# A change to a kernel

A Trainium2 kernel in raw Bass. Each change is traced through the code before it is run; then its result is given, and at the end why.

## The inputs

From the reference program:

~~~python
kernel_name = 'mk_perceiver_d1_seqx_r2_97bf9a'
~~~

The reference program's inputs, by name, type and shape:

~~~text
x: float32 [4, 128, 512]
ctx_1024: float32 [4, 2048, 512]
fside_BxS2_0: float32 [4, 2048]
mask_BxS2_bk0: bool [4, 2048]
L0_xattn_Wq_w: float32 [512, 512]
L0_xattn_Wq_b: float32 [512]
L0_xattn_Wkv_w: float32 [1024, 512]
L0_xattn_Wkv_b: float32 [1024]
L0_xattn_out_w: float32 [512, 512]
L0_xattn_out_b: float32 [512]
L0_attn_Wq: float32 [512, 512]
L0_attn_bq: float32 [512]
L0_attn_Wk: float32 [512, 512]
L0_attn_bk: float32 [512]
L0_attn_Wv: float32 [512, 512]
L0_attn_bv: float32 [512]
L0_attn_Wo: float32 [512, 512]
L0_attn_bo: float32 [512]
L0_ffn_gate_w: float32 [512, 8]
L0_ffn_w1: float32 [8, 512, 2048]
L0_ffn_w2: float32 [8, 2048, 512]
~~~

## The kernel

This version passes the check below. Parts that the changes do not touch are left out, as marked.

~~~python
from contextlib import ExitStack
import concourse.bass as bass
from concourse import mybir
ALU = mybir.AluOpType
ACT = mybir.ActivationFunctionType
AX = mybir.AxisListType
F32 = mybir.dt.float32
F32R = mybir.dt.float32r
BF16 = mybir.dt.bfloat16
I32 = mybir.dt.int32
U8 = mybir.dt.uint8
P = 128
B, T, D = 4, 128, 512
SK = 2048
H, DH = 16, 32
KC = D // P
NCH = SK // P
NJ = B * NCH
STRIPS = P // DH
E, F = 8, 2048
CAP = 2 * T // E
FC = F // P
NQ = F // D
SLOTS = 4
HV = DH + 1
MASKED = 1.0e30
EPS_LN = 1e-5
LO, HI = 1e-7, 1.0 - 1e-7
SCALE = DH ** -0.5
def decoder_layer(nc, x, ctx_t, key_bias, key_mask, wq, bq, wk, bk, wv, bv, wo, bo,
                  sq, sbq, sk, sbk, sv, sbv, so, sbo, gate, w1, w2, out):
    with ExitStack() as ctx:
        def sb(name, shape, dt=F32):
            return ctx.enter_context(nc.sbuf_tensor(name, shape, dt))
        def sem(name):
            return ctx.enter_context(nc.semaphore(name))
        att_w = sb("att_w", [P, 8, KC, D])
        wq_s, wk_s, wv_s, wo_s, sq_s, sk_s, sv_s, so_s = (att_w[:, i] for i in range(8))
        w_hi = sb("w_hi", [P, SLOTS, KC, D], F32R)
        w_lo = sb("w_lo", [P, SLOTS, KC, D], F32R)
        x_s = sb("x_s", [P, B, D])
        norm = sb("norm", [P, B, D])
        gcol = sb("gcol", [P, E])
        qk = sb("qk", [P, 2, B, KC, T])
        qt, kt2 = qk[:, 0], qk[:, 1]
        state = sb("state", [P, B, H, HV])
        run_max = sb("run_max", [P, B, H])
        cols = sb("cols", [P, 4, KC])
        gate_s = sb("gate_s", [P, KC, E])
        ident = sb("ident", [P, P])
# ... lines 51 to 58 left out
        stats = sb("stats", [P, B, 6])
        aggr = sb("aggr", [P, B, 2])
        rstd = sb("rstd", [P, B])
        minus_half = sb("minus_half", [P, B])
        mask_s = sb("mask_s", [NJ, P], U8)
        kb_s = sb("kb_s", [NJ, P])
        kb_m = sb("kb_m", [NJ, P])
        kb_3 = sb("kb_3", [NJ, 3, P], BF16)
        idx = sb("idx", [NJ, 8])
        tri = sb("tri", [NJ, NJ])
        slots = sb("slots", [NJ, NJ + 1])
        pick = sb("pick", [NJ, NJ + 1])
        table = sb("table", [1, 2 * (NJ + 1) + 1], I32)
        gsm = sb("gsm", [P, 4, B * E])
        gred = sb("gred", [P, 4, B])
# ... lines 74 to 76 left out
        attention = ExitStack()
        def early(name, shape, dt=F32):
            return attention.enter_context(nc.sbuf_tensor(name, shape, dt))
        tr = early("tr", [P, KC, B * T])
        big_a = early("big_a", [P, H, P])
        big_b = early("big_b", [P, H, P])
        ctx_s = early("ctx_s", [P, KC, P])
        kt_s = early("kt_s", [P, KC, P])
        q_now = early("q_now", [P, KC, T])
        v_s = early("v_s", [P, B, H, HV])
        bv_b = early("bv_b", [P, D])
        bo_b = early("bo_b", [P, D])
        sbv_b = early("sbv_b", [P, D])
        sbo_b = early("sbo_b", [P, D])
        attention.close()
        x_now = sb("x_now", [P, KC, P])
        xin_hi = sb("xin_hi", [P, KC, P], F32R)
# ... lines 94 to 110 left out
        ps = ctx.enter_context(nc.psum_tensor("ps", [P, 4, 512], F32))
        pk = ctx.enter_context(nc.psum_tensor("pk", [P, 512], F32))
        pv = ctx.enter_context(nc.psum_tensor("pv", [P, 512], F32))
        po = ctx.enter_context(nc.psum_tensor("po", [P, 2, 512], F32))
        banks = [ps[:, 0], ps[:, 1], ps[:, 2], ps[:, 3], pk[:], pv[:], po[:, 0], po[:, 1]]
        rows3 = nc.dram_tensor("rows3", [NJ, 3, P], BF16, kind="Internal").ap()
        in_mask, in_x, in_kv, in_q, in_o, in_s, in_gate, in_cols = (sem(f"in_{n}") for n in (
            "mask", "x", "kv", "q", "o", "s", "gate", "cols"))
        rows_out = sem("rows_out")
        consts = sem("consts")
        act_ok = sem("act_ok"); place_mm = sem("place_mm"); place_ok = sem("place_ok")
# ... lines 122 to 127 left out
        var_ok = sem("var_ok"); rstd_ok = sem("rstd_ok")
        dchain = sem("dchain"); pchain = sem("pchain")
        normed = [sem(f"normed{i}") for i in range(5)]
        tr_mm = [sem(f"tr_mm{i}") for i in range(5)]
        tr_dve = [sem(f"tr_dve{i}") for i in range(5)]
        tr_act = [sem(f"tr_act{i}") for i in range(5)]
        q_mm = sem("q_mm"); q_out = sem("q_out")
        o_mm = sem("o_mm"); o_out = sem("o_out")
        q2_mm = sem("q2_mm"); k2_mm = sem("k2_mm"); v2_mm = sem("v2_mm")
        q2_act = sem("q2_act"); q2_out = sem("q2_out"); k2_out = sem("k2_out"); v2_out = sem("v2_out")
        s2_mm = sem("s2_mm"); s2_clamped = sem("s2_clamped"); e2_ok = sem("e2_ok"); pv2_mm = sem("pv2_mm"); pv2_out = sem("pv2_out")
        o2_mm = sem("o2_mm"); o2_out = sem("o2_out")
        g_mm = sem("g_mm"); g_sub = sem("g_sub"); g_exp = sem("g_exp"); g_ok = sem("g_ok"); pt_g = sem("pt_g")
# ... lines 141 to 143 left out
        raw_in = [sem(f"raw_in{i}") for i in range(2 * NQ)]
        hi_ok = sem("hi_ok"); lo_ok = sem("lo_ok")
        tile_mm = sem("tile_mm")
        x_now_ok = sem("x_now_ok"); xin_staged = sem("xin_staged"); back_staged = sem("back_staged")
        gelu_ok = sem("gelu_ok"); ht_mm = sem("ht_mm"); ht_hi_ok = sem("ht_hi_ok"); ht_lo_ok = sem("ht_lo_ok")
        y_ok = sem("y_ok"); y_hi_ok = sem("y_hi_ok"); y_lo_ok = sem("y_lo_ok"); sc_mm = sem("sc_mm")
        rounded_ok = sem("rounded_ok"); res_ok = sem("res_ok"); stored = sem("stored")
        def chunk_j(eng, t):
            return eng.value_load(table[0:1, bass.ds(t, 1)], min_val=0, max_val=NJ - 1)
        def chunk_b(eng, t):
            return eng.value_load(table[0:1, bass.ds(t + (NJ + 1), 1)], min_val=0, max_val=B - 1)
        def last_chunk(eng):
            eng.wait_ge(table_ok, 2)
            return eng.value_load(table[0:1, 2 * (NJ + 1):2 * (NJ + 1) + 1], min_val=B - 1, max_val=NJ - 1)
        def w_tile(e, i):
            if i < NQ:
                w = w1[bass.ds(e, 1), :, i * D:(i + 1) * D]
            else:
                w = w2[bass.ds(e, 1), (i - NQ) * D:(i - NQ + 1) * D, :]
            return w.rearrange("a (k p) n -> p (a k) n", p=P)
        def prime(eng, *sems):
            for s in sems:
                eng.sem_inc(s, 1)
        block = ctx.enter_context(nc.Block())
        @block.sync
        def _(sp):
            sp.dma_start(mask_s[:], key_mask).then_inc(in_mask, 16)
            sp.dma_start(kb_s[:], key_bias).then_inc(in_mask, 16)
            sp.dma_start(x_s[:], x.rearrange("b t d -> t b d")).then_inc(in_x, 16)
            sp.dma_start(wq_s, wq.rearrange("(k p) n -> p k n", p=P)).then_inc(in_q, 16)
            sp.dma_start(wk_s, wk.rearrange("(k p) n -> p k n", p=P)).then_inc(in_kv, 16)
            sp.dma_start(wv_s, wv.rearrange("(k p) n -> p k n", p=P)).then_inc(in_kv, 16)
            for i, v in enumerate((bq, bk, sbq, sbk)):
                sp.dma_start(cols[:, i, :], v).then_inc(in_cols, 16)
            sp.dma_start(bv_b[:], bv.partition_broadcast(P)).then_inc(in_cols, 16)
            sp.wait_ge(rows_ok, 1)
            sp.dma_start(rows3, kb_3[:]).then_inc(rows_out, 16)
            last = last_chunk(sp)
            sp.wait_ge(rows_out, 16)
            sp.wait_ge(consts, 6)
            with sp.Fori(0, last + 1) as t:
                j = chunk_j(sp, t)
                sp.wait_ge(v_mm, t + 1)
                sp.dma_start(ctx_s[:], ctx_t[bass.ds(j, 1)].rearrange("a p k n -> (a p) k n")).then_inc(ctx_in, 16)
                sp.wait_ge(s_mm, t + 1)
                sp.dma_start(bias3[0:3, :], rows3[bass.ds(j, 1)].rearrange("a r n -> (a r) n")).then_inc(bias_in, 16)
            for used, tiles in ((o_mm, range(0, 4)), (v2_mm, range(4, 7)), (o2_mm, range(7, 8))):
                sp.wait_ge(used, B)
                for i in tiles:
                    sp.dma_start(att_w[:, i], w_tile(0, i)).then_inc(raw_in[i], 16)
            with sp.Fori(1, E) as e:
                for i in range(2 * NQ):
                    sp.wait_ge(lo_ok, e * 8 + (i - 7))
                    sp.dma_start(att_w[:, i], w_tile(e, i)).then_inc(raw_in[i], 16)
            for b in range(B):
                sp.wait_ge(res_ok, b + 1)
                sp.dma_start(out[b], x_s[:, b]).then_inc(stored, 16)
            sp.wait_ge(stored, 16 * B)
        @block.gpsimd
        def _(pool):
            g = nc.gpsimd
            def inverse_roots(i):
                pool.wait_ge(var_ok, i + 1)
                g.tensor_tensor(rstd[:], rstd[:], minus_half[:], ALU.pow).then_inc(rstd_ok, 1)
            g.memset(ident[:], 0.0).then_inc(pchain, 1)
            g.memset(minus_half[:], -0.5).then_inc(pchain, 1)
            g.memset(tri[:], 1.0).then_inc(pchain, 1)
# ... lines 211 to 233 left out
                pool.wait_ge(s_mm, t + 1)
                g.tensor_copy(q_now[:], qt[:, bass.ds(b, 1)].rearrange("p a k n -> p (a k) n")).then_inc(q_staged, 1)
            inverse_roots(1)
            for i in range(SLOTS):
                pool.wait_ge(raw_in[i], 16)
                g.tensor_copy(w_hi[:, i], att_w[:, i]).then_inc(hi_ok, 1)
                pool.wait_ge(hi_ok, i + 1)
                g.tensor_tensor(w_lo[:, i], att_w[:, i], w_hi[:, i], ALU.subtract).then_inc(lo_ok, 1)
            inverse_roots(2)
            def stage(e):
                if isinstance(e, int):
# ... lines 245 to 262 left out
        def _(act):
            a = nc.scalar
            prime(act, pt_act)
            def transposed(i):
                for c in (1, 3):
                    act.wait_ge(tr_mm[i], c + 1)
                    a.copy(tr[:, c], ps[:, c]).then_inc(tr_act[i], 1)
            def k_evacuate(t):
                act.wait_ge(k_mm, t + 1)
                for c in range(KC):
                    ins = a.activation(kt_s[:, c], pk[:, c * P:(c + 1) * P], ACT.Identity, bias=cols[:, 1, c:c + 1])
                ins.then_inc(k_out, 1)
            def softmax_chunk(t, more):
                act.wait_ge(negm_ok, 2 * t + 2)
                act.wait_ge(summed, t + 1)
                a.activation(alpha[:], mdiff[:], ACT.Exp).then_inc(alpha_ok, 1)
                for c in range(STRIPS):
                    for g in range(KC):
                        h = c * KC + g
                        ins = a.activation(big_a[:, h], ps[:, c, g * P:(g + 1) * P], ACT.Exp, bias=negm[:, h:h + 1])
                    ins.then_inc(p_ok, 1)
                if more:
                    k_evacuate(t + 1)
                act.wait_ge(pt_mm, 4 * t + 4)
                a.copy(big_b[:, 3 * KC:4 * KC].rearrange("p h k -> p (h k)"), ps[:, 3]).then_inc(pt_act, 1)
            transposed(0)
            last = last_chunk(act)
            act.wait_ge(in_q, 16)
            act.dma_start(wo_s, wo.rearrange("(k p) n -> p k n", p=P)).then_inc(in_o, 16)
            act.dma_start(bo_b[:], bo.partition_broadcast(P)).then_inc(in_o, 16)
            for w, s in ((sq, sq_s), (sk, sk_s), (sv, sv_s), (so, so_s)):
                act.dma_start(s, w.rearrange("(k p) n -> p k n", p=P)).then_inc(in_s, 16)
            act.dma_start(sbv_b[:], sbv.partition_broadcast(P)).then_inc(in_s, 16)
            act.dma_start(sbo_b[:], sbo.partition_broadcast(P)).then_inc(in_s, 16)
            act.dma_start(gate_s[:], gate.rearrange("(k p) e -> p k e", p=P)).then_inc(in_gate, 16)
            act.wait_ge(in_cols, 80)
            k_evacuate(0)
            with act.Fori(0, last) as t:
                softmax_chunk(t, True)
            softmax_chunk(last, False)
            transposed(1)
            transposed(2)
            for c in range(KC):
                act.wait_ge(q2_mm, c + 1)
                a.activation(qt[:, :, c], ps[:, c].rearrange("p (b t) -> p b t", b=B), ACT.Identity,
                             bias=cols[:, 2, c:c + 1]).then_inc(q2_act, 1)
            for c in range(KC):
                act.wait_ge(k2_mm, c + 1)
                a.activation(kt2[:, :, c], banks[4 + c].rearrange("p (b t) -> p b t", b=B), ACT.Identity,
                             bias=cols[:, 3, c:c + 1]).then_inc(q2_act, 1)
            for u in range(2 * B):
                half = big_a if u % 2 == 0 else big_b
                act.wait_ge(s2_clamped, u + 1)
                a.activation(half[:, 8:16], half[:, 0:8], ACT.Exp).then_inc(e2_ok, 1)
            transposed(3)
            transposed(4)
            act.wait_ge(g_sub, 1)
            a.activation(gsm[:, 2], gsm[:, 1], ACT.Exp).then_inc(g_exp, 1)
            for i in range(4):
# ... lines 322 to 334 left out
            def transposed_hi(e, q):
                act.wait_ge(ht_mm, e * 4 + (q + 1))
                a.copy(ht_hi[:, q * 4:q * 4 + 4].rearrange("p c n -> p (c n)"), po[:, 1]).then_inc(ht_hi_ok, 1)
# ... lines 338 to 362 left out
        def _(dve):
# ... lines 364 to 366 left out
            def link(ins):
                ins.then_inc(dchain, 1)
                links[0] += 1
                dve.wait_ge(dchain, links[0])
            def layer_norm(i):
                for b in range(B):
                    ins = v.bn_stats(stats[:, b], x_s[:, b])
                link(ins)
                for b in range(B):
                    ins = v.bn_aggr(aggr[:, b], stats[:, b])
                link(ins)
                v.tensor_scalar(rstd[:], aggr[:, :, 1], EPS_LN, None, ALU.add).then_inc(var_ok, 1)
                ln_count[0] += 1
                dve.wait_ge(rstd_ok, ln_count[0])
                for b in range(B):
                    v.tensor_scalar(norm[:, b], x_s[:, b], aggr[:, b, 0:1], rstd[:, b:b + 1],
                                    ALU.subtract, ALU.mult).then_inc(normed[i], 1)
            def transposed(i):
                for c in (0, 2):
                    dve.wait_ge(tr_mm[i], c + 1)
                    v.tensor_copy(tr[:, c], ps[:, c]).then_inc(tr_dve[i], 1)
            def heads(ap):
                return ap.rearrange("p (g j d) -> p j g d", j=STRIPS, d=DH)
            prime(dve, summed, pt_dve)
# ... lines 391 to 411 left out
            v.tensor_copy(table[:, 0:n_at], pv[0:1, 0:n_at]).then_inc(table_ok, 1)
            v.tensor_scalar(table[:, n_at:n_at + 1], pv[0:1, n_at:n_at + 1], -1.0, None, ALU.add).then_inc(table_ok, 1)
            dve.wait_ge(in_x, 16)
            layer_norm(0)
            transposed(0)
            dve.wait_ge(in_cols, 80)
            for c in range(KC):
                dve.wait_ge(q_mm, c + 1)
                v.tensor_scalar(qt[:, :, c], ps[:, c].rearrange("p (b t) -> p b t", b=B), cols[:, 0, c:c + 1],
                                SCALE, ALU.add, ALU.mult).then_inc(q_out, 1)
            def v_evacuate(t):
                dve.wait_ge(v_mm, t + 2)
                v.tensor_tensor(v_s[:, 0].rearrange("p (j g) d -> p j g d", j=STRIPS)[:, :, :, 0:DH],
                                heads(pv[:]), heads(bv_b[:]), ALU.add).then_inc(v_out, 1)
# ... lines 426 to 462 left out
                v.tensor_tensor(heads(norm[:, b]), state[:, b].rearrange("p (j g) d -> p j g d", j=STRIPS)[:, :, :, 0:DH],
                                norm_c[:, b].rearrange("p (j g) -> p j g", j=STRIPS).unsqueeze(3).broadcast_to([P, STRIPS, KC, DH]),
                                ALU.mult).then_inc(normed[1], 1)
            dve.wait_ge(in_o, 32)
            for b in range(B):
                ins = v.tensor_tensor(x_s[:, b], x_s[:, b], bo_b[:], ALU.add)
            link(ins)
            transposed(1)
            for b in range(B):
                dve.wait_ge(o_mm, b + 1)
                ins = v.tensor_tensor(x_s[:, b], x_s[:, b], ps[:, b], ALU.add)
                ins.then_inc(o_out, 1)
            dve.wait_ge(o_out, B)
            layer_norm(2)
            transposed(2)
            for c in range(KC):
                dve.wait_ge(q2_act, c + 1)
                link(v.tensor_scalar(qt[:, :, c], qt[:, :, c], SCALE, LO, ALU.mult, ALU.max))
                v.tensor_scalar(qt[:, :, c], qt[:, :, c], HI, None, ALU.min).then_inc(q2_out, 1)
            for c in range(KC):
                dve.wait_ge(q2_act, KC + c + 1)
                v.tensor_scalar(kt2[:, :, c], kt2[:, :, c], LO, HI, ALU.max, ALU.min).then_inc(k2_out, 1)
            dve.wait_ge(in_s, 96)
            for b in range(B):
                dve.wait_ge(v2_mm, b + 1)
                dst = v_s[:, b].rearrange("p (j g) d -> p j g d", j=STRIPS)[:, :, :, 0:DH]
                link(v.tensor_tensor(dst, heads(ps[:, b]), heads(sbv_b[:]), ALU.add))
                v.tensor_scalar(dst, dst, LO, HI, ALU.max, ALU.min).then_inc(v2_out, 1)
            def clamp_scores(u):
                half = big_a if u % 2 == 0 else big_b
                dve.wait_ge(s2_mm, u + 1)
                v.tensor_scalar(half[:, 0:8].rearrange("p h k -> p (h k)"),
                                ps[:, 2 * (u % 2):2 * (u % 2) + 2].rearrange("p c n -> p (c n)"),
                                LO, HI, ALU.max, ALU.min).then_inc(s2_clamped, 1)
# ... lines 497 to 508 left out
                if c == 1:
                    dve.wait_ge(pv2_out, u + 1)
                    v.tensor_scalar(norm[:, b], norm[:, b], LO, HI, ALU.max, ALU.min).then_inc(normed[3], 1)
            clamp_scores(0)
            for u in range(2 * B):
                if u + 1 < 2 * B:
                    clamp_scores(u + 1)
                normalise(u)
            transposed(3)
            for b in range(B):
                dve.wait_ge(o2_mm, b + 1)
                link(v.tensor_tensor(norm[:, b], ps[:, b], sbo_b[:], ALU.add))
                link(v.tensor_scalar(norm[:, b], norm[:, b], LO, HI, ALU.max, ALU.min))
                ins = v.tensor_tensor(x_s[:, b], x_s[:, b], norm[:, b], ALU.add)
            link(ins)
            layer_norm(4)
            transposed(4)
            def by_batch(i):
                return gsm[:, i].rearrange("p (b e) -> p b e", b=B)
            def wide(i):
                return gred[:, i].unsqueeze(2).broadcast_to([P, B, E])
            g_psum = pk[:, 0:B * E].rearrange("p (b e) -> p b e", b=B)
            dve.wait_ge(g_mm, 1)
            link(v.tensor_reduce(gred[:, 0], g_psum, AX.X, ALU.max))
            v.tensor_tensor(by_batch(1), g_psum, wide(0), ALU.subtract).then_inc(g_sub, 1)
            dve.wait_ge(g_exp, 1)
# ... lines 535 to 600 left out
        def _(pe):
# ... lines 602 to 613 left out
                ins = mm(pv[:], ctx_s[:, k], wv_s[:, k], start=k == 0, stop=k == KC - 1, skip_group_check=True)
                if k == KC - 1:
                    ins.then_inc(v_mm, 1)
            def transpose_all(i):
                pe.wait_ge(normed[i], B)
                for c in range(KC):
                    for b in range(B):
                        ins = nc.tensor.transpose(ps[:, c, b * T:(b + 1) * T], norm[:, b, c * P:(c + 1) * P], ident[:])
                    ins.then_inc(tr_mm[i], 1)
            def transposed(i):
                pe.wait_ge(tr_dve[i], 2)
                pe.wait_ge(tr_act[i], 2)
            def project_t(w, dst, done):
                for g in range(KC):
                    for k in range(KC):
                        ins = mm(dst[g], w[:, k, g * P:(g + 1) * P], tr[:, k], start=k == 0, stop=k == KC - 1)
                    ins.then_inc(done, 1)
            def project(w, dst, done):
                for b in range(B):
                    for k in range(KC):
                        ins = mm(dst[b], tr[:, k, b * T:(b + 1) * T], w[:, k], start=k == 0, stop=k == KC - 1)
                    ins.then_inc(done, 1)
            prime(pe, v_mm, s_mm)
            pe.wait_ge(consts, 11)
            pe.wait_ge(act_ok, 1)
# ... lines 639 to 641 left out
            mm(pv[0:1, NJ + 1:2 * (NJ + 1)], idx[:, 2:3], pick[:], start=True, stop=True)
            mm(pv[0:1, 2 * (NJ + 1):2 * (NJ + 1) + 1], idx[:, 7:8], idx[:, 5:6], start=True, stop=True).then_inc(table_mm, 1)
            last = last_chunk(pe)
            transpose_all(0)
            transposed(0)
            pe.wait_ge(in_q, 16)
            project_t(wq_s, banks[0:4], q_mm)
            def scores(t):
                pe.wait_ge(bias_in, t * 16 + 16)
                pe.wait_ge(q_staged, t + 1)
# ... lines 652 to 679 left out
            def chunk(t, more):
                scores(t)
                if more:
                    k_project(t + 1)
                for c in range(STRIPS):
                    if more:
                        v_project(t + 1, c)
                    turn_probs(t, c)
                    if c:
                        values(t, c - 1)
                values(t, STRIPS - 1)
# ... lines 691 to 695 left out
            with pe.Fori(0, last) as t:
                chunk(t, True)
            chunk(last, False)
            transpose_all(1)
            transposed(1)
            pe.wait_ge(in_o, 32)
            project(wo_s, banks[0:4], o_mm)
            transpose_all(2)
            transposed(2)
            pe.wait_ge(in_s, 96)
            pe.wait_ge(summed, last + 2)
            project_t(sq_s, banks[0:4], q2_mm)
            project_t(sk_s, banks[4:8], k2_mm)
            pe.wait_ge(q2_act, KC)
            project(sv_s, banks[0:4], v2_mm)
            def scores2(u):
                b, c0 = u // 2, 2 * (u % 2)
                if u == 0:
                    pe.wait_ge(q2_out, KC)
                    pe.wait_ge(k2_out, KC)
                    pe.wait_ge(v2_out, B)
                if u >= 2:
                    pe.wait_ge(s2_clamped, u - 1)
                for g in range(KC):
                    for c in (c0, c0 + 1):
                        r = slice(c * DH, (c + 1) * DH)
                        ins = mm(ps[:, c, g * P:(g + 1) * P], kt2[r, b, g], qt[r, b, g], start=True, stop=True)
                ins.then_inc(s2_mm, 1)
            def values2(u):
                b, c = u // 2, u % 2
                half = big_a if c == 0 else big_b
                pe.wait_ge(e2_ok, u + 1)
                if u >= 2:
                    pe.wait_ge(pv2_out, u - 1)
                for h in range(8):
                    ins = mm(po[:, c, h * HV:(h + 1) * HV], half[:, 8 + h], v_s[:, b, 8 * c + h], start=True, stop=True)
                ins.then_inc(pv2_mm, 1)
            scores2(0)
            for u in range(2 * B):
                if u + 1 < 2 * B:
                    scores2(u + 1)
                values2(u)
            transpose_all(3)
            transposed(3)
            project(so_s, banks[0:4], o2_mm)
            transpose_all(4)
            transposed(4)
            pe.wait_ge(in_gate, 16)
            for b in range(B):
                for k in range(KC):
                    ins = mm(pk[:, b * E:(b + 1) * E], tr[:, k, b * T:(b + 1) * T], gate_s[:, k], start=k == 0, stop=k == KC - 1)
            ins.then_inc(g_mm, 1)
            pe.wait_ge(g_ok, 1)
            nc.tensor.transpose(pv[0:B * E, 0:T], gsm[:, 3], ident[:]).then_inc(pt_g, 1)
            pe.wait_ge(slot_ok, 1)
# ... lines 751 to 820 left out
_INS = ["x", "ctx_t", "key_bias", "key_mask", "wq", "bq", "wk", "bk", "wv", "bv", "wo", "bo",
        "sq", "sbq", "sk", "sbk", "sv", "sbv", "so", "sbo", "gate", "w1", "w2"]
def kernel(**inputs):
# ... lines 824 to 827 left out
    def columns(v):
        return v.reshape(KC, P).T
# ... lines 830 to 847 left out
    for name in _INS:
        v = np.ascontiguousarray(laid[name])
        arrays[f"in_{name}"] = v
        args.append(nc.dram_tensor(f"in_{name}", v.shape, mybir.dt.from_np(v.dtype), kind="ExternalInput").ap())
    args.append(nc.dram_tensor("out", (B, T, D), F32, kind="ExternalOutput").ap())
# ... lines 853 to 856 left out
~~~

## The check

Each version is built for the chip and then run in the instruction-level simulator with its race detector on. The run must end, and the outputs must be finite and agree with the reference within bounds. A version can fail by a data race, a semaphore race, a deadlock, NaN or inf, wrong values, a read of memory that it has not written, or a refusal by the build. The simulator fills memory that was never written with NaN and refuses most reads of bytes that still belong to an earlier tile. The race detector takes semaphore waits and drains, with what follows from them, as order. Queue order serves between TensorE's matmuls and transposes, except in the row-tile case below; on another engine it does not order a compute instruction's write after an earlier compute instruction's read, whatever the distance. It also counts as data races, when nothing orders them, two engines on one PSUM bank and 32-partition quadrant, reads included; two matmuls from different row tiles of one tiling mode into one bank and quadrant; and two Pool instructions in which different Q7 cores both read or both write the same 16 partitions, the cores being counted from each operand's start partition. A wait on an engine's compute instruction covers its earlier compute instructions. Most reads of SBUF or PSUM bytes last written under another tensor's name are refused, padding included.

## Change 1, to the kernel above

~~~diff
--- before.py
+++ after.py
@@ -43,6 +43,7 @@
         gcol = sb("gcol", [P, E])
         qk = sb("qk", [P, 2, B, KC, T])
         qt, kt2 = qk[:, 0], qk[:, 1]
+        tr_gate = qt
         state = sb("state", [P, B, H, HV])
         run_max = sb("run_max", [P, B, H])
         cols = sb("cols", [P, 4, KC])
@@ -60,14 +61,6 @@
         aggr = sb("aggr", [P, B, 2])
         rstd = sb("rstd", [P, B])
         minus_half = sb("minus_half", [P, B])
-        mask_s = sb("mask_s", [NJ, P], U8)
-        kb_s = sb("kb_s", [NJ, P])
-        kb_m = sb("kb_m", [NJ, P])
-        kb_3 = sb("kb_3", [NJ, 3, P], BF16)
-        idx = sb("idx", [NJ, 8])
-        tri = sb("tri", [NJ, NJ])
-        slots = sb("slots", [NJ, NJ + 1])
-        pick = sb("pick", [NJ, NJ + 1])
         table = sb("table", [1, 2 * (NJ + 1) + 1], I32)
         gsm = sb("gsm", [P, 4, B * E])
         gred = sb("gred", [P, 4, B])
@@ -77,17 +70,28 @@
         attention = ExitStack()
         def early(name, shape, dt=F32):
             return attention.enter_context(nc.sbuf_tensor(name, shape, dt))
-        tr = early("tr", [P, KC, B * T])
+        tr_hi = early("tr_hi", [P, KC, B * T], F32R)
+        tr_lo = early("tr_lo", [P, KC, B * T], F32R)
         big_a = early("big_a", [P, H, P])
-        big_b = early("big_b", [P, H, P])
         ctx_s = early("ctx_s", [P, KC, P])
         kt_s = early("kt_s", [P, KC, P])
         q_now = early("q_now", [P, KC, T])
         v_s = early("v_s", [P, B, H, HV])
         bv_b = early("bv_b", [P, D])
         bo_b = early("bo_b", [P, D])
-        sbv_b = early("sbv_b", [P, D])
-        sbo_b = early("sbo_b", [P, D])
+        start = ExitStack()
+        def first(name, shape, dt=F32):
+            return start.enter_context(nc.sbuf_tensor(name, shape, dt))
+        mask_s = first("mask_s", [NJ, P], U8)
+        kb_s = first("kb_s", [NJ, P])
+        kb_m = first("kb_m", [NJ, P])
+        kb_3 = first("kb_3", [NJ, 3, P], BF16)
+        idx = first("idx", [NJ, 8])
+        tri = first("tri", [NJ, NJ])
+        slots = first("slots", [NJ, NJ + 1])
+        pick = first("pick", [NJ, NJ + 1])
+        start.close()
+        big_b = early("big_b", [P, H, P])
         attention.close()
         x_now = sb("x_now", [P, KC, P])
         xin_hi = sb("xin_hi", [P, KC, P], F32R)
@@ -113,9 +117,12 @@
         pv = ctx.enter_context(nc.psum_tensor("pv", [P, 512], F32))
         po = ctx.enter_context(nc.psum_tensor("po", [P, 2, 512], F32))
         banks = [ps[:, 0], ps[:, 1], ps[:, 2], ps[:, 3], pk[:], pv[:], po[:, 0], po[:, 1]]
+        logits = po[:, 1, 8 * HV:8 * HV + B * E]
         rows3 = nc.dram_tensor("rows3", [NJ, 3, P], BF16, kind="Internal").ap()
-        in_mask, in_x, in_kv, in_q, in_o, in_s, in_gate, in_cols = (sem(f"in_{n}") for n in (
-            "mask", "x", "kv", "q", "o", "s", "gate", "cols"))
+        in_mask, in_x, in_kv, in_bo, in_sb, in_gate, in_cols = (sem(f"in_{n}") for n in (
+            "mask", "x", "kv", "bo", "sb", "gate", "cols"))
+        in_wq, in_wo, in_sq, in_sk, in_sv, in_so = (sem(f"in_{n}") for n in ("wq", "wo", "sq", "sk", "sv", "so"))
+        att_hi_ok = sem("att_hi_ok"); att_lo_ok = sem("att_lo_ok")
         rows_out = sem("rows_out")
         consts = sem("consts")
         act_ok = sem("act_ok"); place_mm = sem("place_mm"); place_ok = sem("place_ok")
@@ -129,8 +136,8 @@
         dchain = sem("dchain"); pchain = sem("pchain")
         normed = [sem(f"normed{i}") for i in range(5)]
         tr_mm = [sem(f"tr_mm{i}") for i in range(5)]
-        tr_dve = [sem(f"tr_dve{i}") for i in range(5)]
-        tr_act = [sem(f"tr_act{i}") for i in range(5)]
+        tr_hi_ok = [sem(f"tr_hi_ok{i}") for i in range(5)]
+        tr_lo_ok = [sem(f"tr_lo_ok{i}") for i in range(4)]
         q_mm = sem("q_mm"); q_out = sem("q_out")
         o_mm = sem("o_mm"); o_out = sem("o_out")
         q2_mm = sem("q2_mm"); k2_mm = sem("k2_mm"); v2_mm = sem("v2_mm")
@@ -148,6 +155,13 @@
         gelu_ok = sem("gelu_ok"); ht_mm = sem("ht_mm"); ht_hi_ok = sem("ht_hi_ok"); ht_lo_ok = sem("ht_lo_ok")
         y_ok = sem("y_ok"); y_hi_ok = sem("y_hi_ok"); y_lo_ok = sem("y_lo_ok"); sc_mm = sem("sc_mm")
         rounded_ok = sem("rounded_ok"); res_ok = sem("res_ok"); stored = sem("stored")
+        SPLITS = ((wq_s, 0, in_wq), (wo_s, 2, in_wo), (sq_s, 3, in_sq), (sk_s, 0, in_sk), (sv_s, 1, in_sv), (so_s, 3, in_so))
+        TURN_BANKS = [[4, 5, 6, 7], [4, 5, 6, 7], [4, 5, 6, 7], [4] * 4, [4] * 4]
+        V2_BANKS = [0, 1, 2, 4]
+        def turned(i, b):
+            return banks[TURN_BANKS[i][b]].rearrange("p (k t) -> p k t", k=KC)
+        def of_batch(tensor, b):
+            return tensor[:, :, b * T:(b + 1) * T]
         def chunk_j(eng, t):
             return eng.value_load(table[0:1, bass.ds(t, 1)], min_val=0, max_val=NJ - 1)
         def chunk_b(eng, t):
@@ -170,7 +184,7 @@
             sp.dma_start(mask_s[:], key_mask).then_inc(in_mask, 16)
             sp.dma_start(kb_s[:], key_bias).then_inc(in_mask, 16)
             sp.dma_start(x_s[:], x.rearrange("b t d -> t b d")).then_inc(in_x, 16)
-            sp.dma_start(wq_s, wq.rearrange("(k p) n -> p k n", p=P)).then_inc(in_q, 16)
+            sp.dma_start(wq_s, wq.rearrange("(k p) n -> p k n", p=P)).then_inc(in_wq, 16)
             sp.dma_start(wk_s, wk.rearrange("(k p) n -> p k n", p=P)).then_inc(in_kv, 16)
             sp.dma_start(wv_s, wv.rearrange("(k p) n -> p k n", p=P)).then_inc(in_kv, 16)
             for i, v in enumerate((bq, bk, sbq, sbk)):
@@ -187,10 +201,15 @@
                 sp.dma_start(ctx_s[:], ctx_t[bass.ds(j, 1)].rearrange("a p k n -> (a p) k n")).then_inc(ctx_in, 16)
                 sp.wait_ge(s_mm, t + 1)
                 sp.dma_start(bias3[0:3, :], rows3[bass.ds(j, 1)].rearrange("a r n -> (a r) n")).then_inc(bias_in, 16)
-            for used, tiles in ((o_mm, range(0, 4)), (v2_mm, range(4, 7)), (o2_mm, range(7, 8))):
-                sp.wait_ge(used, B)
-                for i in tiles:
-                    sp.dma_start(att_w[:, i], w_tile(0, i)).then_inc(raw_in[i], 16)
+            sp.wait_ge(v_out, last + 1)
+            sp.dma_start(bv_b[:], sbv.partition_broadcast(P)).then_inc(in_sb, 16)
+            sp.dma_start(bo_b[:], sbo.partition_broadcast(P)).then_inc(in_sb, 16)
+            sp.wait_ge(v_mm, last + 2)
+            sp.wait_ge(att_lo_ok, 5)
+            for i in range(2 * NQ - 1):
+                sp.dma_start(att_w[:, i], w_tile(0, i)).then_inc(raw_in[i], 16)
+            sp.wait_ge(att_lo_ok, 6)
+            sp.dma_start(att_w[:, 7], w_tile(0, 7)).then_inc(raw_in[7], 16)
             with sp.Fori(1, E) as e:
                 for i in range(2 * NQ):
                     sp.wait_ge(lo_ok, e * 8 + (i - 7))
@@ -202,9 +221,10 @@
         @block.gpsimd
         def _(pool):
             g = nc.gpsimd
-            def inverse_roots(i):
-                pool.wait_ge(var_ok, i + 1)
-                g.tensor_tensor(rstd[:], rstd[:], minus_half[:], ALU.pow).then_inc(rstd_ok, 1)
+            def inverse_roots(n):
+                for b in range(B):
+                    pool.wait_ge(var_ok, n * B + b + 1)
+                    g.tensor_tensor(rstd[:, b:b + 1], rstd[:, b:b + 1], minus_half[:, b:b + 1], ALU.pow).then_inc(rstd_ok, 1)
             g.memset(ident[:], 0.0).then_inc(pchain, 1)
             g.memset(minus_half[:], -0.5).then_inc(pchain, 1)
             g.memset(tri[:], 1.0).then_inc(pchain, 1)
@@ -234,11 +254,6 @@
                 pool.wait_ge(s_mm, t + 1)
                 g.tensor_copy(q_now[:], qt[:, bass.ds(b, 1)].rearrange("p a k n -> p (a k) n")).then_inc(q_staged, 1)
             inverse_roots(1)
-            for i in range(SLOTS):
-                pool.wait_ge(raw_in[i], 16)
-                g.tensor_copy(w_hi[:, i], att_w[:, i]).then_inc(hi_ok, 1)
-                pool.wait_ge(hi_ok, i + 1)
-                g.tensor_tensor(w_lo[:, i], att_w[:, i], w_hi[:, i], ALU.subtract).then_inc(lo_ok, 1)
             inverse_roots(2)
             def stage(e):
                 if isinstance(e, int):
@@ -263,10 +278,13 @@
         def _(act):
             a = nc.scalar
             prime(act, pt_act)
-            def transposed(i):
-                for c in (1, 3):
-                    act.wait_ge(tr_mm[i], c + 1)
-                    a.copy(tr[:, c], ps[:, c]).then_inc(tr_act[i], 1)
+            def split_att(n):
+                w, slot, landed = SPLITS[n]
+                act.wait_ge(landed, 16)
+                a.copy(w_hi[:, slot], w).then_inc(att_hi_ok, 1)
+            def transposed(i, b):
+                act.wait_ge(tr_mm[i], b + 1)
+                a.copy(of_batch(tr_hi, b), turned(i, b)).then_inc(tr_hi_ok[i], 1)
             def k_evacuate(t):
                 act.wait_ge(k_mm, t + 1)
                 for c in range(KC):
@@ -285,37 +303,61 @@
                     k_evacuate(t + 1)
                 act.wait_ge(pt_mm, 4 * t + 4)
                 a.copy(big_b[:, 3 * KC:4 * KC].rearrange("p h k -> p (h k)"), ps[:, 3]).then_inc(pt_act, 1)
-            transposed(0)
             last = last_chunk(act)
-            act.wait_ge(in_q, 16)
-            act.dma_start(wo_s, wo.rearrange("(k p) n -> p k n", p=P)).then_inc(in_o, 16)
-            act.dma_start(bo_b[:], bo.partition_broadcast(P)).then_inc(in_o, 16)
-            for w, s in ((sq, sq_s), (sk, sk_s), (sv, sv_s), (so, so_s)):
-                act.dma_start(s, w.rearrange("(k p) n -> p k n", p=P)).then_inc(in_s, 16)
-            act.dma_start(sbv_b[:], sbv.partition_broadcast(P)).then_inc(in_s, 16)
-            act.dma_start(sbo_b[:], sbo.partition_broadcast(P)).then_inc(in_s, 16)
+            split_att(0)
+            act.dma_start(wo_s, wo.rearrange("(k p) n -> p k n", p=P)).then_inc(in_wo, 16)
+            act.dma_start(bo_b[:], bo.partition_broadcast(P)).then_inc(in_bo, 16)
+            for w, s, landed in ((sq, sq_s, in_sq), (sk, sk_s, in_sk), (sv, sv_s, in_sv), (so, so_s, in_so)):
+                act.dma_start(s, w.rearrange("(k p) n -> p k n", p=P)).then_inc(landed, 16)
             act.dma_start(gate_s[:], gate.rearrange("(k p) e -> p k e", p=P)).then_inc(in_gate, 16)
+            for b in range(B):
+                transposed(0, b)
+            split_att(1)
+            split_att(2)
+            act.wait_ge(q_mm, KC)
+            split_att(3)
+            split_att(4)
             act.wait_ge(in_cols, 80)
             k_evacuate(0)
             with act.Fori(0, last) as t:
                 softmax_chunk(t, True)
             softmax_chunk(last, False)
-            transposed(1)
-            transposed(2)
+            for i in (1, 2):
+                for b in range(B):
+                    transposed(i, b)
             for c in range(KC):
                 act.wait_ge(q2_mm, c + 1)
-                a.activation(qt[:, :, c], ps[:, c].rearrange("p (b t) -> p b t", b=B), ACT.Identity,
+                a.activation(qt[:, :, c], banks[4 + c].rearrange("p (b t) -> p b t", b=B), ACT.Identity,
                              bias=cols[:, 2, c:c + 1]).then_inc(q2_act, 1)
+            split_att(5)
             for c in range(KC):
                 act.wait_ge(k2_mm, c + 1)
-                a.activation(kt2[:, :, c], banks[4 + c].rearrange("p (b t) -> p b t", b=B), ACT.Identity,
+                a.activation(kt2[:, :, c], ps[:, c].rearrange("p (b t) -> p b t", b=B), ACT.Identity,
                              bias=cols[:, 3, c:c + 1]).then_inc(q2_act, 1)
-            for u in range(2 * B):
+            def split_first(i, used):
+                act.wait_ge(raw_in[i], 16)
+                act.wait_ge(used, KC)
+                a.copy(w_hi[:, i], att_w[:, i]).then_inc(hi_ok, 1)
+            def exps2(u):
                 half = big_a if u % 2 == 0 else big_b
                 act.wait_ge(s2_clamped, u + 1)
                 a.activation(half[:, 8:16], half[:, 0:8], ACT.Exp).then_inc(e2_ok, 1)
-            transposed(3)
-            transposed(4)
+            def gate_transposed(b):
+                act.wait_ge(tr_mm[4], b + 1)
+                a.copy(tr_gate[:, b], turned(4, b)).then_inc(tr_hi_ok[4], 1)
+            exps2(0)
+            for u in range(2 * B):
+                if u + 1 < 2 * B:
+                    exps2(u + 1)
+                if u >= 2 and u % 2 == 0:
+                    transposed(3, u // 2 - 1)
+                if u >= 3 and u % 2 == 1:
+                    gate_transposed((u - 3) // 2)
+                if u in (1, 3, 5):
+                    split_first(u // 2, (k2_mm, v2_mm, o_mm)[u // 2])
+            transposed(3, B - 1)
+            split_first(3, o2_mm)
+            gate_transposed(B - 1)
             act.wait_ge(g_sub, 1)
             a.activation(gsm[:, 2], gsm[:, 1], ACT.Exp).then_inc(g_exp, 1)
             for i in range(4):
@@ -368,23 +410,22 @@
                 ins.then_inc(dchain, 1)
                 links[0] += 1
                 dve.wait_ge(dchain, links[0])
-            def layer_norm(i):
-                for b in range(B):
-                    ins = v.bn_stats(stats[:, b], x_s[:, b])
-                link(ins)
-                for b in range(B):
-                    ins = v.bn_aggr(aggr[:, b], stats[:, b])
-                link(ins)
-                v.tensor_scalar(rstd[:], aggr[:, :, 1], EPS_LN, None, ALU.add).then_inc(var_ok, 1)
+            def statistics(b):
+                link(v.bn_stats(stats[:, b], x_s[:, b]))
+                link(v.bn_aggr(aggr[:, b], stats[:, b]))
+                v.tensor_scalar(rstd[:, b:b + 1], aggr[:, b, 1:2], EPS_LN, None, ALU.add).then_inc(var_ok, 1)
+            def normed_batch(i, b):
                 ln_count[0] += 1
                 dve.wait_ge(rstd_ok, ln_count[0])
-                for b in range(B):
-                    v.tensor_scalar(norm[:, b], x_s[:, b], aggr[:, b, 0:1], rstd[:, b:b + 1],
-                                    ALU.subtract, ALU.mult).then_inc(normed[i], 1)
-            def transposed(i):
-                for c in (0, 2):
-                    dve.wait_ge(tr_mm[i], c + 1)
-                    v.tensor_copy(tr[:, c], ps[:, c]).then_inc(tr_dve[i], 1)
+                v.tensor_scalar(norm[:, b], x_s[:, b], aggr[:, b, 0:1], rstd[:, b:b + 1],
+                                ALU.subtract, ALU.mult).then_inc(normed[i], 1)
+            def transposed(i, b):
+                dve.wait_ge(tr_hi_ok[i], b + 1)
+                v.tensor_tensor(of_batch(tr_lo, b), turned(i, b), of_batch(tr_hi, b), ALU.subtract).then_inc(tr_lo_ok[i], 1)
+            def split_att(n):
+                w, slot, _ = SPLITS[n]
+                dve.wait_ge(att_hi_ok, n + 1)
+                v.tensor_tensor(w_lo[:, slot], w, w_hi[:, slot], ALU.subtract).then_inc(att_lo_ok, 1)
             def heads(ap):
                 return ap.rearrange("p (g j d) -> p j g d", j=STRIPS, d=DH)
             prime(dve, summed, pt_dve)
@@ -412,13 +453,24 @@
             v.tensor_copy(table[:, 0:n_at], pv[0:1, 0:n_at]).then_inc(table_ok, 1)
             v.tensor_scalar(table[:, n_at:n_at + 1], pv[0:1, n_at:n_at + 1], -1.0, None, ALU.add).then_inc(table_ok, 1)
             dve.wait_ge(in_x, 16)
-            layer_norm(0)
-            transposed(0)
+            for b in range(B):
+                statistics(b)
+            split_att(0)
+            for b in range(B):
+                normed_batch(0, b)
+            for b in range(B):
+                transposed(0, b)
             dve.wait_ge(in_cols, 80)
             for c in range(KC):
                 dve.wait_ge(q_mm, c + 1)
                 v.tensor_scalar(qt[:, :, c], ps[:, c].rearrange("p (b t) -> p b t", b=B), cols[:, 0, c:c + 1],
                                 SCALE, ALU.add, ALU.mult).then_inc(q_out, 1)
+            dve.wait_ge(in_bo, 16)
+            for b in range(B):
+                ins = v.tensor_tensor(x_s[:, b], x_s[:, b], bo_b[:], ALU.add)
+            link(ins)
+            for n in range(1, 5):
+                split_att(n)
             def v_evacuate(t):
                 dve.wait_ge(v_mm, t + 2)
                 v.tensor_tensor(v_s[:, 0].rearrange("p (j g) d -> p j g d", j=STRIPS)[:, :, :, 0:DH],
@@ -463,31 +515,36 @@
                 v.tensor_tensor(heads(norm[:, b]), state[:, b].rearrange("p (j g) d -> p j g d", j=STRIPS)[:, :, :, 0:DH],
                                 norm_c[:, b].rearrange("p (j g) -> p j g", j=STRIPS).unsqueeze(3).broadcast_to([P, STRIPS, KC, DH]),
                                 ALU.mult).then_inc(normed[1], 1)
-            dve.wait_ge(in_o, 32)
-            for b in range(B):
-                ins = v.tensor_tensor(x_s[:, b], x_s[:, b], bo_b[:], ALU.add)
-            link(ins)
-            transposed(1)
-            for b in range(B):
+            for b in range(B):
+                transposed(1, b)
+            def cross_output(b):
                 dve.wait_ge(o_mm, b + 1)
-                ins = v.tensor_tensor(x_s[:, b], x_s[:, b], ps[:, b], ALU.add)
-                ins.then_inc(o_out, 1)
-            dve.wait_ge(o_out, B)
-            layer_norm(2)
-            transposed(2)
+                link(v.tensor_tensor(x_s[:, b], x_s[:, b], ps[:, b], ALU.add))
+                statistics(b)
+            cross_output(0)
+            for b in range(1, B):
+                cross_output(b)
+                normed_batch(2, b - 1)
+            normed_batch(2, B - 1)
+            for b in range(B):
+                transposed(2, b)
+            def values_out(b):
+                dst = v_s[:, b].rearrange("p (j g) d -> p j g d", j=STRIPS)[:, :, :, 0:DH]
+                dve.wait_ge(v2_mm, b + 1)
+                link(v.tensor_tensor(dst, heads(banks[V2_BANKS[b]]), heads(bv_b[:]), ALU.add))
+                v.tensor_scalar(dst, dst, LO, HI, ALU.max, ALU.min).then_inc(v2_out, 1)
+            dve.wait_ge(in_sb, 32)
+            for b in range(B - 1):
+                values_out(b)
             for c in range(KC):
                 dve.wait_ge(q2_act, c + 1)
                 link(v.tensor_scalar(qt[:, :, c], qt[:, :, c], SCALE, LO, ALU.mult, ALU.max))
                 v.tensor_scalar(qt[:, :, c], qt[:, :, c], HI, None, ALU.min).then_inc(q2_out, 1)
+            split_att(5)
             for c in range(KC):
                 dve.wait_ge(q2_act, KC + c + 1)
                 v.tensor_scalar(kt2[:, :, c], kt2[:, :, c], LO, HI, ALU.max, ALU.min).then_inc(k2_out, 1)
-            dve.wait_ge(in_s, 96)
-            for b in range(B):
-                dve.wait_ge(v2_mm, b + 1)
-                dst = v_s[:, b].rearrange("p (j g) d -> p j g d", j=STRIPS)[:, :, :, 0:DH]
-                link(v.tensor_tensor(dst, heads(ps[:, b]), heads(sbv_b[:]), ALU.add))
-                v.tensor_scalar(dst, dst, LO, HI, ALU.max, ALU.min).then_inc(v2_out, 1)
+            values_out(B - 1)
             def clamp_scores(u):
                 half = big_a if u % 2 == 0 else big_b
                 dve.wait_ge(s2_mm, u + 1)
@@ -509,26 +566,37 @@
                 if c == 1:
                     dve.wait_ge(pv2_out, u + 1)
                     v.tensor_scalar(norm[:, b], norm[:, b], LO, HI, ALU.max, ALU.min).then_inc(normed[3], 1)
+            def self_output(b):
+                dve.wait_ge(o2_mm, b + 1)
+                link(v.tensor_tensor(norm[:, b], pv[:], bo_b[:], ALU.add))
+                v.tensor_scalar(norm[:, b], norm[:, b], LO, HI, ALU.max, ALU.min).then_inc(o2_out, 1)
+                dve.wait_ge(o2_out, b + 1)
+                link(v.tensor_tensor(x_s[:, b], x_s[:, b], norm[:, b], ALU.add))
+                statistics(b)
+                normed_batch(4, b)
+            def split_first(i):
+                dve.wait_ge(hi_ok, i + 1)
+                v.tensor_tensor(w_lo[:, i], att_w[:, i], w_hi[:, i], ALU.subtract).then_inc(lo_ok, 1)
             clamp_scores(0)
             for u in range(2 * B):
                 if u + 1 < 2 * B:
                     clamp_scores(u + 1)
+                if u >= 2 and u % 2 == 0:
+                    transposed(3, u // 2 - 1)
                 normalise(u)
-            transposed(3)
-            for b in range(B):
-                dve.wait_ge(o2_mm, b + 1)
-                link(v.tensor_tensor(norm[:, b], ps[:, b], sbo_b[:], ALU.add))
-                link(v.tensor_scalar(norm[:, b], norm[:, b], LO, HI, ALU.max, ALU.min))
-                ins = v.tensor_tensor(x_s[:, b], x_s[:, b], norm[:, b], ALU.add)
-            link(ins)
-            layer_norm(4)
-            transposed(4)
+                if u >= 2 and u % 2 == 0:
+                    self_output(u // 2 - 1)
+                if u in (1, 3, 5):
+                    split_first(u // 2)
+            transposed(3, B - 1)
+            self_output(B - 1)
+            split_first(3)
             def by_batch(i):
                 return gsm[:, i].rearrange("p (b e) -> p b e", b=B)
             def wide(i):
                 return gred[:, i].unsqueeze(2).broadcast_to([P, B, E])
-            g_psum = pk[:, 0:B * E].rearrange("p (b e) -> p b e", b=B)
-            dve.wait_ge(g_mm, 1)
+            g_psum = logits[:].rearrange("p (b e) -> p b e", b=B)
+            dve.wait_ge(g_mm, B)
             link(v.tensor_reduce(gred[:, 0], g_psum, AX.X, ALU.max))
             v.tensor_tensor(by_batch(1), g_psum, wide(0), ALU.subtract).then_inc(g_sub, 1)
             dve.wait_ge(g_exp, 1)
@@ -614,25 +682,24 @@
                 ins = mm(pv[:], ctx_s[:, k], wv_s[:, k], start=k == 0, stop=k == KC - 1, skip_group_check=True)
                 if k == KC - 1:
                     ins.then_inc(v_mm, 1)
-            def transpose_all(i):
-                pe.wait_ge(normed[i], B)
-                for c in range(KC):
-                    for b in range(B):
-                        ins = nc.tensor.transpose(ps[:, c, b * T:(b + 1) * T], norm[:, b, c * P:(c + 1) * P], ident[:])
-                    ins.then_inc(tr_mm[i], 1)
-            def transposed(i):
-                pe.wait_ge(tr_dve[i], 2)
-                pe.wait_ge(tr_act[i], 2)
-            def project_t(w, dst, done):
+            def turn_batch(i, b):
+                pe.wait_ge(normed[i], b + 1)
+                for k in range(KC):
+                    ins = nc.tensor.transpose(turned(i, b)[:, k], norm[:, b, k * P:(k + 1) * P], ident[:])
+                ins.then_inc(tr_mm[i], 1)
+            def product(dst, pairs):
+                for n, (l, r) in enumerate(pairs):
+                    ins = mm(dst, l, r, start=n == 0, stop=n == len(pairs) - 1, skip_group_check=True)
+                return ins
+            def project_t(slot, dst, done):
                 for g in range(KC):
-                    for k in range(KC):
-                        ins = mm(dst[g], w[:, k, g * P:(g + 1) * P], tr[:, k], start=k == 0, stop=k == KC - 1)
-                    ins.then_inc(done, 1)
-            def project(w, dst, done):
-                for b in range(B):
-                    for k in range(KC):
-                        ins = mm(dst[b], tr[:, k, b * T:(b + 1) * T], w[:, k], start=k == 0, stop=k == KC - 1)
-                    ins.then_inc(done, 1)
+                    cols_g = slice(g * P, (g + 1) * P)
+                    product(dst[g], [(w[:, slot, k, cols_g], t[:, k]) for k in range(KC)
+                                     for w, t in ((w_hi, tr_hi), (w_lo, tr_hi), (w_hi, tr_lo))]).then_inc(done, 1)
+            def project(slot, b, dst, done):
+                now = slice(b * T, (b + 1) * T)
+                product(dst, [(t[:, k, now], w[:, slot, k]) for k in range(KC)
+                              for w, t in ((w_hi, tr_hi), (w_lo, tr_hi), (w_hi, tr_lo))]).then_inc(done, 1)
             prime(pe, v_mm, s_mm)
             pe.wait_ge(consts, 11)
             pe.wait_ge(act_ok, 1)
@@ -642,10 +709,11 @@
             mm(pv[0:1, NJ + 1:2 * (NJ + 1)], idx[:, 2:3], pick[:], start=True, stop=True)
             mm(pv[0:1, 2 * (NJ + 1):2 * (NJ + 1) + 1], idx[:, 7:8], idx[:, 5:6], start=True, stop=True).then_inc(table_mm, 1)
             last = last_chunk(pe)
-            transpose_all(0)
-            transposed(0)
-            pe.wait_ge(in_q, 16)
-            project_t(wq_s, banks[0:4], q_mm)
+            for b in range(B):
+                turn_batch(0, b)
+            pe.wait_ge(tr_lo_ok[0], B)
+            pe.wait_ge(att_lo_ok, 1)
+            project_t(0, banks[0:4], q_mm)
             def scores(t):
                 pe.wait_ge(bias_in, t * 16 + 16)
                 pe.wait_ge(q_staged, t + 1)
@@ -696,18 +764,28 @@
             with pe.Fori(0, last) as t:
                 chunk(t, True)
             chunk(last, False)
-            transpose_all(1)
-            transposed(1)
-            pe.wait_ge(in_o, 32)
-            project(wo_s, banks[0:4], o_mm)
-            transpose_all(2)
-            transposed(2)
-            pe.wait_ge(in_s, 96)
-            pe.wait_ge(summed, last + 2)
-            project_t(sq_s, banks[0:4], q2_mm)
-            project_t(sk_s, banks[4:8], k2_mm)
-            pe.wait_ge(q2_act, KC)
-            project(sv_s, banks[0:4], v2_mm)
+            for b in range(B):
+                turn_batch(1, b)
+            for b in range(B):
+                pe.wait_ge(tr_lo_ok[1], b + 1)
+                project(2, b, banks[b], o_mm)
+            pe.wait_ge(att_lo_ok, 5)
+            def values_project(b):
+                pe.wait_ge(tr_lo_ok[2], b + 1)
+                project(1, b, banks[V2_BANKS[b]], v2_mm)
+            turn_batch(2, 0)
+            turn_batch(2, 1)
+            values_project(0)
+            turn_batch(2, 2)
+            values_project(1)
+            turn_batch(2, 3)
+            values_project(2)
+            pe.wait_ge(tr_lo_ok[2], B)
+            project_t(3, banks[4:8], q2_mm)
+            pe.wait_ge(v2_out, B - 1)
+            project_t(0, banks[0:4], k2_mm)
+            pe.wait_ge(q2_act, 1)
+            values_project(3)
             def scores2(u):
                 b, c0 = u // 2, 2 * (u % 2)
                 if u == 0:
@@ -730,21 +808,40 @@
                 for h in range(8):
                     ins = mm(po[:, c, h * HV:(h + 1) * HV], half[:, 8 + h], v_s[:, b, 8 * c + h], start=True, stop=True)
                 ins.then_inc(pv2_mm, 1)
+            def out_project(b):
+                pe.wait_ge(tr_lo_ok[3], b + 1)
+                pe.wait_ge(att_lo_ok, 6)
+                if b:
+                    pe.wait_ge(o2_out, b)
+                project(3, b, pv[:], o2_mm)
+            def turn_gate(b):
+                pe.wait_ge(tr_lo_ok[3], b + 1)
+                turn_batch(4, b)
+            def gate_project(b, u):
+                pe.wait_ge(tr_hi_ok[4], b + 1)
+                pe.wait_ge(pv2_out, u)
+                for k in range(KC):
+                    ins = mm(logits[:, b * E:(b + 1) * E], tr_gate[:, b, k], gate_s[:, k], start=k == 0, stop=k == KC - 1)
+                ins.then_inc(g_mm, 1)
+            pe.wait_ge(in_gate, 16)
             scores2(0)
             for u in range(2 * B):
                 if u + 1 < 2 * B:
                     scores2(u + 1)
+                if u >= 4 and u % 2 == 0:
+                    gate_project(u // 2 - 2, u)
+                if u >= 2 and u % 2 == 0:
+                    turn_batch(3, u // 2 - 1)
                 values2(u)
-            transpose_all(3)
-            transposed(3)
-            project(so_s, banks[0:4], o2_mm)
-            transpose_all(4)
-            transposed(4)
-            pe.wait_ge(in_gate, 16)
-            for b in range(B):
-                for k in range(KC):
-                    ins = mm(pk[:, b * E:(b + 1) * E], tr[:, k, b * T:(b + 1) * T], gate_s[:, k], start=k == 0, stop=k == KC - 1)
-            ins.then_inc(g_mm, 1)
+                if u >= 2 and u % 2 == 0:
+                    out_project(u // 2 - 1)
+                if u >= 3 and u % 2 == 1:
+                    turn_gate((u - 3) // 2)
+            turn_batch(3, B - 1)
+            gate_project(B - 2, 2 * B)
+            out_project(B - 1)
+            turn_gate(B - 1)
+            gate_project(B - 1, 2 * B)
             pe.wait_ge(g_ok, 1)
             nc.tensor.transpose(pv[0:B * E, 0:T], gsm[:, 3], ident[:]).then_inc(pt_g, 1)
             pe.wait_ge(slot_ok, 1)
~~~

### Trace

1. The diff, in order.
- Allocation: `tr_gate = qt` is an alias. `mask_s` to `pick` move into a scope closed before `big_b`. `tr` becomes `tr_hi` and `tr_lo`. `sbv_b` and `sbo_b` go away.
- PSUM and semaphores: `logits` is columns 264 to 295 of bank 7. There are per-weight `in_*`, `att_hi_ok`, `att_lo_ok`, `tr_hi_ok`[5] and `tr_lo_ok`[4], plus `SPLITS`, `TURN_BANKS` and `V2_BANKS`.
- SP: new waits before reloading `bv_b`, `bo_b` and `att_w`.
- Pool: the inverse root runs per batch, and the four first weight splits leave.
- ACT: weight splits, per-batch transposes, gate transposes and `split_first`.
- DVE: per-batch statistics, `tr_lo`, `values_out`, `self_output` and `split_first`.
- PE: per-batch turns, three-term products, and interleaving in the self-attention loop.

2. Does the space grow? Early buffers lose `tr`, `sbv_b` and `sbo_b` (8192+2048+2048 bytes) and gain 16384. The moved constants take about 2.7 KiB, which fits inside the 8192 bytes of `big_b`. The permanent region shrinks, so there is room.

3. Could `big_b` overwrite start-up data still being read? `kb_3` is last read by the DMA counted by `rows_out`. SP waits `rows_out` 16 before it loads `bias3`, `scores` waits `bias_in`, and the printed `big_b` copy waits `pt_mm`. `idx` and `pick` are read before `table_mm`, and `last_chunk(act)` waits `table_ok` 2. This closes for the printed write; `turn_probs` and its DVE evacuations are left out.

4. Weight slots. Slot 0 holds wq, then sk: ACT waits `q_mm` 4 before `split_att(3)`, and DVE follows by `att_hi_ok` 4. Slot 3 holds sq, then so: `split_att(5)` follows four `q2_mm` waits. The expert reuse in `split_first` waits `k2_mm`, `v2_mm`, `o_mm` and `o2_mm`, 4 each, for slots 0 to 3. These match the projections that used those slots.

5. SP reloads. Raw tiles 0 to 6 wait `att_lo_ok` 5, so DVE has read wq, wo, sq, sk and sv; `v_mm` last+2 (prime plus last+1 chunks) covers wk and wv. Tile 7 waits `att_lo_ok` 6. `bv_b` waits `v_out` last+1, and the `bo_b` addition is earlier on DVE and linked. These close.

6. Layer norm. `var_ok` and `rstd_ok` run 1-4, 5-8 and 9-12, agreeing with `n * B + b + 1` and `ln_count`. Can `x_s += bo_b` overtake the `normed_batch(0, b)` reads? DVE queue order is not enough, but DVE waits `tr_hi_ok[0]`, which follows `tr_mm[0]`, which follows `normed[0]`. Closed.

7. Cross-attention tail and banks 0 to 7. `turn_batch(1, b)` reuses banks 4 to 7 after `normed[1]`, an increment made late on DVE. `values_project(0..2)` writes banks 0, 1 and 2 after `normed[2]`, which follows the `cross_output` reads. `project_t(0, banks[0:4])` waits `v2_out` 3. `values_project(3)` writes bank 4 after `q2_act` 1. `scores2(0)` waits `v2_out` 4, so bank 4 has been read by then. Closed.

8. Is `tr_gate` safe on top of `qt`? `gate_transposed(b)` waits `tr_mm[4]` b+1. That PE transpose comes after `scores2(2b)` and `scores2(2b+1)`, the last readers of `qt[:, b]`, and a wait on a PE instruction covers its earlier ones. Closed.

9. Can `logits` collide in bank 7 with `normalise` of odd u? `gate_project(b, u)` waits `pv2_out` u. At u=4 this is normalise(3) finished; normalise(5) cannot start before `values2(5)`, later on PE. Each start flag clears the bank's bits but not its data (the Trainium skill, PSUM page), and the four k matmuls are consecutive, so finished columns survive. Closed.

10. Does the loop deadlock? Take b=0: PE `turn_batch(3, 0)` at u=2 needs normalise(1); ACT `transposed(3, 0)` at u=2 follows `exps2(3)`, which needs `scores2(3)`, already issued at u=2. DVE follows, then `out_project(0)`, `self_output(0)`, `turn_gate(0)` at u=3, ACT `gate_transposed(0)` at u=3, and `gate_project(0, 4)`. Each wait points backwards. The tail also supplies `o2_mm` 4 before `split_first(3, o2_mm)`. No cycle.

11. Bank 4 (`pk`) carries both turns: `TURN_BANKS` rows 3 and 4 are both `[4] * 4`. Writers on PE are turn(3, b) and turn(4, b). Readers are ACT and DVE for turn 3, and ACT alone for turn 4.
- turn(4, b) after turn(3, b): `turn_gate` has `pe.wait_ge(tr_lo_ok[3], b + 1)`, so both reads are done.
- turn(3, 1) at u=4: `gate_project(0, 4)` comes first and waits `tr_hi_ok[4]` 1, so ACT's read of turn(4, 0) is done.
- turn(3, 2) at u=6: `gate_project(1, 6)` comes first and waits `tr_hi_ok[4]` 2. Closed.

12. The last one, turn(3, 3), is outside the loop, and there the order is reversed:
`turn_batch(3, B - 1)`
`gate_project(B - 2, 2 * B)`
At u=7 PE ran `turn_gate(2)`, so turn(4, 2) sits in `pk`. The next PE work is turn(3, 3) into `pk`, whose only wait is `normed[3]` 4. The `tr_hi_ok[4]` 3 wait comes afterwards. Does another path cover ACT's `a.copy(tr_gate[:, b], turned(4, b))` for b=2?

13. `normed[3]` 4 comes from normalise(7), printed as waiting `pv2_out` 8. Its input is `values2(7)`, issued before `turn_gate(2)`; that needs `e2_ok` 8, from `exps2(7)`, run by ACT at its u=6. ACT's `gate_transposed(2)` is at u=7, later. `turn_gate(2)` waits `tr_lo_ok[3]` 3 and `normed[4]` 3, both from work before turn(4, 2) exists. On DVE at u=7 there is no clamp, no `transposed` and no `self_output`. Part of normalise is left out, but its printed increment depends on none of the ACT read in any printed line.

14. So PE can write all 128 partitions of bank 4 while ACT reads the same bank, or before it reads, replacing batch 2's gate input with batch 3's attention output. PE queue order does not bind ACT. The Trainium skill's PSUM page says TensorE writing against a ScalarE read in one bank and quadrant raises a collision and is not arbitrated. normalise(7) may well have finished already, since `turn_gate(2)` waits for the long `self_output(2)` chain on DVE, which precedes normalise(7). The overlap is plausible in time, and the pair is unordered in any case.

15. Remaining tail: `out_project(3)` waits `o2_out` 3 for `pv`; `turn_gate(3)` waits `tr_lo_ok[3]` 4; `g_mm` reaches 4 as DVE waits. These close.

16. Forecast: the unordered PE write of turn(3, 3) into `pk` against ACT's read of turn(4, 2) should be reported as a data race with a bank conflict. Wrong gate values are a possible consequence, ranked below because they depend on timing. No build refusal, hang or unwritten read was found in the printed lines.

Verdict before the run: it fails with a data race (chance of passing: 6 in 100).

### Result

The version failed with a data race.

~~~text
PsumBankConflict: PSUM bank conflict (core 0): Activation READ(pk) and the earlier PE WRITE(pk) both use PSUM bank 4, partitions 0-31, and nothing orders them: the earlier instruction is PE instruction #1284 and engine Activation is only synchronized with PE instructions through #1280.
Prior Instruction I-2244 :  PE Matmult out=[dt.float32@pk_set+384:[[512, 128], [1, 128]]] in=[dt.float32@ident_set:[[128, 128], [1, 128]], dt.float32@norm_set+1920:[[2048, 128], [1, 128]]] start_tensor_calc=True stop_tensor_calc=True is_transpose=True tile_size=(128, 128) tile_position=(0, 0)  update:S[tr_mm3]++1
Current Instruction I-525 : ACT TensorCopy wait:S[tr_mm4]>=3 out=[dt.float32@qk_set+1024:[[4096, 128], [1, 512]]] in=[dt.float32@pk_set:[[512, 128], [1, 512]]]  update:S[tr_hi_ok4]++1
~~~

## Trying a fix

Step 12 found this: PE #1284, update `tr_mm3`, is a transpose of turn(3, 3) into bank 4; ACT I-525, waiting `tr_mm4` 3, is batch 2's `tr_gate` copy. ACT is synchronized only through #1280. The `tr_hi_ok[4]` 3 wait must precede the turn.

~~~diff
--- before.py
+++ after.py
@@ -838,6 +838,6 @@
                 if u >= 3 and u % 2 == 1:
                     turn_gate((u - 3) // 2)
+            gate_project(B - 2, 2 * B)
             turn_batch(3, B - 1)
-            gate_project(B - 2, 2 * B)
             out_project(B - 1)
             turn_gate(B - 1)
~~~

`gate_project(2, 8)` now waits `tr_hi_ok[4]` 3 before turn(3, 3) writes bank 4, the order the loop already uses. Its other wait, `pv2_out` 8, needs only normalise(7), which `normed[3]` 4 follows anyway. ACT's copy needs only `turn_gate(2)`, already issued, so no cycle arises. No space or semaphore count changes. The remaining risk is a later fault in the expert stage, whose left-out lines must agree with the moved weight splits. Chance of passing: 86 in 100.

The patched version passed the check.

The pass confirms the reordering and bears out the forecast; the patched version was not run on a chip. It cures the fault by adopting the loop's order. The last attention turn now waits for ACT's third gate copy. Sending that turn to bank 0 through row 3 of `TURN_BANKS` might also serve, untested. The concern about left-out expert lines did not materialize.

## Why change 1 failed

A TensorE write and a ScalarE read of one bank and quadrant need an order between the engines, by the check's rule and the Trainium skill's PSUM page. Before the change, the turns used `ps`, and `transposed(3)` held PE for both evacuations before `transpose_all(4)`. A chip would be exposed to a collision or to batch 3's data copied as batch 2's gate input (not run).

The trace in hindsight. The trace's forecast was right. Steps 12 and 13 decided it.

Step 14 reasons wrongly where it says "normalise(7) may well have finished already, since `turn_gate(2)` waits for the long `self_output(2)` chain". That chain precedes normalise(7) on DVE, so the increment that releases `turn_gate(2)` comes before normalise(7). The missing order stands without that timing argument.

Step 2's "The permanent region shrinks, so there is room" does not follow: early buffers grow 16384 − 12288 = 4096 bytes, against 2728 moved. The run having started settles the space.

Steps 3 and 13 touched left-out lines and said so. The pass of the patched version supports the closures of steps 4 to 11.

To carry over. When a software-pipelined loop reuses a buffer, check that in its hand-written tail too every rewrite is ordered after the last reads of the earlier contents, here by `gate_project` before `turn_batch`. A semaphore wait placed after the rewriting instruction does not protect the earlier reader.
